# A change to a kernel

A Trainium2 kernel in raw Bass. Each change is traced through the code before it is run; then its result is given, and at the end why.

## The inputs

From the reference program:

~~~python
kernel_name = 'mk_dlrm_tower_d1_rec_r8_9a1bc7'
~~~

The reference program's inputs, by name, type and shape:

~~~text
dense_ctx: float32 [1024, 16]
ids: int32 [1024, 32]
tbl_0: float32 [125000, 16]
tbl_1: float32 [12500, 16]
tbl_2: float32 [125000, 16]
tbl_3: float32 [1000, 16]
tbl_4: float32 [1250, 16]
tbl_5: float32 [1250, 16]
tbl_6: float32 [1000, 16]
tbl_7: float32 [12500, 16]
tbl_8: float32 [12500, 16]
tbl_9: float32 [125000, 16]
tbl_10: float32 [12500, 16]
tbl_11: float32 [1250, 16]
tbl_12: float32 [12500, 16]
tbl_13: float32 [12500, 16]
tbl_14: float32 [125000, 16]
tbl_15: float32 [125000, 16]
tbl_16: float32 [1250, 16]
tbl_17: float32 [1000, 16]
tbl_18: float32 [12500, 16]
tbl_19: float32 [12500, 16]
tbl_20: float32 [12500, 16]
tbl_21: float32 [125000, 16]
tbl_22: float32 [1000, 16]
tbl_23: float32 [1000, 16]
tbl_24: float32 [125000, 16]
tbl_25: float32 [125000, 16]
tbl_26: float32 [1000, 16]
tbl_27: float32 [1000, 16]
tbl_28: float32 [1000, 16]
tbl_29: float32 [125000, 16]
tbl_30: float32 [1250, 16]
tbl_31: float32 [1000, 16]
W_top1: float32 [208, 512]
b_top1: float32 [512]
W_top2: float32 [512, 256]
b_top2: float32 [256]
W_top3: float32 [256, 1]
L0_rec_W0: float32 [32, 32, 64]
L0_rec_W1: float32 [32, 64, 64]
L0_rec_W2: float32 [32, 64, 64]
~~~

## The kernel

This version passes the check below.

~~~python
from contextlib import ExitStack
import concourse.bass as bass
from concourse import mybir
F32 = mybir.dt.float32
BF16 = mybir.dt.bfloat16
I32 = mybir.dt.int32
ALU = mybir.AluOpType
ACT = mybir.ActivationFunctionType
AXX = mybir.AxisListType.X
P = 128
BATCH, FIELDS, DIM, UNITS = 1024, 32, 16, 64
QUADS = 4
PAIRS = 16
JS = BATCH // PAIRS // QUADS
GCOLS = JS * DIM
COLS = QUADS * GCOLS
HALF = COLS // 2
ROWS = HALF // DIM
SUMS = 5
SQ = 2 * SUMS
TS, SS = FIELDS // 4, UNITS // 32
RING = 4
BANKS = 4
GATHERED = 16 * JS
REPLICATED = 16 * 4
STACKED = 16 * QUADS
LOOPS = (PAIRS - 2) // 2
MLP1, MLP2 = 512, 256
def cin_tower(nc, ids, base, table, pick, w0_ab, w0, w1, w2, dense, wt1, bt1, wt2, bt2, wt3, out):
    ctx = ExitStack()
    with ctx:
        def sb(name, shape, dt=F32):
            return ctx.enter_context(nc.sbuf_tensor(name, shape, dt))
        def sem(name):
            return ctx.enter_context(nc.semaphore(name))
        ids_sb = sb("ids_sb", [P, BATCH // QUADS], I32)
        base_sb = sb("base_sb", [P, 1], I32)
        rows_sb = sb("rows_sb", [P, BATCH // QUADS], I32)
        emb = [sb(f"emb{b}", [P, GCOLS]) for b in range(2)]
        rest = sb("rest", [P, GCOLS])
        split = sb("split", [P, 3, GCOLS], BF16)
        stack = [sb(f"stack{b}", [3 * FIELDS, COLS], BF16) for b in range(2)]
        xrep = [sb(f"xrep{b}", [P, TS, COLS]) for b in range(2)]
        x_dram = nc.dram_tensor("x_scratch", (2, FIELDS, COLS), F32, kind="Internal").ap()
        pick_sb = sb("pick_sb", [3 * FIELDS, SUMS * P], BF16)
        w0_sb = sb("w0_sb", [P, SUMS, UNITS])
        w1_sb = sb("w1_sb", [P, TS, SS, UNITS])
        w2_sb = sb("w2_sb", [P, TS, SS, UNITS])
        squares = sb("squares", [P, SUMS, COLS])
        prod = [sb(f"prod{r}", [P, SS, COLS]) for r in range(RING)]
        y = [sb(f"y{n}", [P, HALF]) for n in range(3)]
        yrep1 = sb("yrep1", [P, SS, COLS])
        yrep2 = [sb(f"yrep2_{b}", [P, SS, COLS]) for b in range(2)]
        zt = sb("zt", [P, 3, PAIRS * ROWS])
        pick_f = prod[0][0:3 * FIELDS, 0, 0:SUMS * P]
        w0_a = prod[1][:, 0, 0:4 * UNITS]
        w0_b = prod[1][:, 0, 4 * UNITS:8 * UNITS]
        w0_diag = prod[1][0:FIELDS, 1, 0:UNITS]
        w0_rsum = prod[1][0:FIELDS, 1, UNITS:2 * UNITS]
        w0_csum = prod[1][0:FIELDS, 1, 2 * UNITS:3 * UNITS]
        w0_rows = prod[2][0:FIELDS, :, :].rearrange("m s n -> m (s n)")
        w0_cols = prod[3][0:FIELDS, :, :].rearrange("m s n -> m (s n)")
        wt1_sb = sb("wt1_sb", [P, 3, MLP1])
        wtd_sb = sb("wtd_sb", [DIM, MLP1])
        wt2_sb = sb("wt2_sb", [P, MLP1 // P, MLP2])
        wt3_sb = sb("wt3_sb", [P, MLP2 // P])
        bt1_sb = sb("bt1_sb", [P, MLP1 // P])
        bt2_sb = sb("bt2_sb", [P, MLP2 // P])
        dense_sb = sb("dense_sb", [DIM, 2, PAIRS * ROWS])
        h1 = xrep[0][:, 0:4, :].rearrange("p k (c n) -> p k c n", c=2)
        h2 = xrep[1][:, 0:2, :].rearrange("p k (c n) -> p k c n", c=2)
        score = yrep1[0:1, 0, :]
        acc = [ctx.enter_context(nc.psum_tensor(f"acc{n}", [P, HALF], F32)) for n in range(3)]
        sums = [ctx.enter_context(nc.psum_tensor(f"sums{n}", [P, HALF], F32)) for n in range(BANKS)]
        ids_in = sem("ids_in")
        rows_ready = sem("rows_ready")
        gathered = [sem(f"gathered{b}") for b in range(2)]
        split_step = sem("split_step")
        stack_in = [sem(f"stack_in{b}") for b in range(2)]
        x_stored = [sem(f"x_stored{b}") for b in range(2)]
        xrep_in = [[sem(f"xrep_in{b}_{t}") for t in range(TS)] for b in range(2)]
        pick_in = sem("pick_in")
        pick_ready = sem("pick_ready")
        w0_in = sem("w0_in")
        w0_step = sem("w0_step")
        w12_in = sem("w12_in")
        mlp_in = sem("mlp_in")
        sums_ready = sem("sums_ready")
        squared = sem("squared")
        layer0_done = sem("layer0_done")
        relued = [sem(f"relued{n}") for n in range(3)]
        reduced = [sem(f"reduced{n}") for n in range(3)]
        yrep1_in = sem("yrep1_in")
        yrep2_in = [sem(f"yrep2_in{b}") for b in range(2)]
        prod_ready = sem("prod_ready")
        prod_used = sem("prod_used")
        h1_done = sem("h1_done")
        h1_ready = sem("h1_ready")
        h2_done = sem("h2_done")
        h2_ready = sem("h2_ready")
        y_done = sem("y_done")
        y_ready = sem("y_ready")
        out_stored = sem("out_stored")
        def uses(half, par, ahead):
            return half + (par + ahead) // 2 + 1
        block = ctx.enter_context(nc.Block())
        @block.gpsimd
        def _(pool):
            pool.wait_ge(ids_in, 32)
            nc.gpsimd.tensor_tensor(rows_sb[:], ids_sb[:], base_sb[:].to_broadcast([P, BATCH // QUADS]),
                                    ALU.add).then_inc(rows_ready, 1)
            pool.wait_ge(rows_ready, 1)
            for p in range(PAIRS):
                par = p % 2
                if p >= 2:
                    pool.wait_ge(x_stored[par], 16 * (p // 2))
                    pool.wait_ge(split_step, 4 * (p - 1))
                for j in range(JS):
                    nc.gpsimd.indirect_dma_start(
                        emb[par][:, j * DIM:j * DIM + DIM], None, table,
                        bass.IndirectOffsetOnAxis(ap=rows_sb[:, JS * p + j:JS * p + j + 1], axis=0),
                    ).then_inc(gathered[par], 16)
                now = emb[par][:]
                pool.wait_ge(gathered[par], GATHERED * (p // 2 + 1))
                if p >= 1:
                    pool.wait_ge(stack_in[1 - par], STACKED * ((p + 1) // 2))
                nc.gpsimd.tensor_copy(split[:, 0, :], now).then_inc(split_step, 1)
                pool.wait_ge(split_step, 4 * p + 1)
                nc.gpsimd.tensor_tensor(rest[:], now, split[:, 0, :], ALU.subtract).then_inc(split_step, 1)
                pool.wait_ge(split_step, 4 * p + 2)
                nc.gpsimd.tensor_copy(split[:, 1, :], rest[:]).then_inc(split_step, 1)
                pool.wait_ge(split_step, 4 * p + 3)
                nc.gpsimd.tensor_tensor(split[:, 2, :], rest[:], split[:, 1, :], ALU.subtract).then_inc(split_step, 1)
        @block.sync
        def _(sp):
            def store_x(p, par, half):
                sp.wait_ge(gathered[par], GATHERED * (half + 1))
                sp.dma_start(x_dram[par].rearrange("m (q x) -> q m x", q=QUADS), emb[par][:]
                             ).then_inc(x_stored[par], 16)
            def load_stack(p, par, half):
                sp.wait_ge(split_step, 4 * p + 4)
                for q in range(QUADS):
                    sp.dma_start(stack[par][:, GCOLS * q:GCOLS * q + GCOLS],
                                 split[FIELDS * q:FIELDS * q + FIELDS, :, :]).then_inc(stack_in[par], 16)
            def load_xrep(p, par, half, before):
                sp.wait_ge(x_stored[par], 16 * (half + 1))
                sp.nop(nofuse=True)
                for t in range(TS):
                    if before is not None:
                        sp.wait_ge(prod_ready, before + t + 1)
                    src = x_dram[par:par + 1, 4 * t:4 * t + 4, :].to_broadcast([32, 4, COLS])
                    sp.dma_start(xrep[par][:, t, :], src).then_inc(xrep_in[par][t], 16)
            sp.dma_start(ids_sb[:], ids).then_inc(ids_in, 16)
            sp.dma_start(base_sb[:], base).then_inc(ids_in, 16)
            sp.dma_start(w0_a, w0_ab[:, 0, :]).then_inc(w0_in, 16)
            sp.dma_start(w0_b, w0_ab[:, 1, :]).then_inc(w0_in, 16)
            sp.dma_start(w0_diag, bass.AP(w0.tensor, w0.offset, [[(FIELDS + 1) * UNITS, FIELDS], [1, UNITS]])
                         ).then_inc(w0_in, 16)
            sp.dma_start(w0_rows, w0.rearrange("m h k -> m (h k)")).then_inc(w0_in, 16)
            sp.dma_start(w0_cols.rearrange("h (m k) -> h m k", k=UNITS), w0.rearrange("m h k -> h m k")
                         ).then_inc(w0_in, 16)
            store_x(0, 0, 0)
            load_stack(0, 0, 0)
            load_xrep(0, 0, 0, None)
            store_x(1, 1, 0)
            load_stack(1, 1, 0)
            load_xrep(1, 1, 0, None)
            sp.wait_ge(prod_ready, TS)
            store_x(2, 0, 1)
            load_stack(2, 0, 1)
            with sp.Fori(0, LOOPS - 1) as i:
                for par in (1, 0):
                    p = 2 * i + 2 - par
                    half = i + 1 - par
                    load_xrep(p + 1, 1 - par, half + par, 16 * p)
                    store_x(p + 2, par, half + 1)
                    load_stack(p + 2, par, half + 1)
            p = PAIRS - 3
            load_xrep(p + 1, 0, p // 2 + 1, 16 * p)
            store_x(p + 2, 1, p // 2 + 1)
            load_stack(p + 2, 1, p // 2 + 1)
            p = PAIRS - 2
            load_xrep(p + 1, 1, p // 2, 16 * p)
            sp.wait_ge(y_ready, 1)
            sp.dma_start(out, score).then_inc(out_stored, 16)
            sp.wait_ge(out_stored, 16)
        @block.scalar
        def _(act):
            def replicate(dst, src, arrived):
                pitch = src.ap[0][0]
                for s in range(SS):
                    for c in range(2):
                        act.dma_start(dst[:, s, HALF * c:HALF * c + HALF],
                                      bass.AP(src.tensor, src.offset + (UNITS * c + 32 * s) * pitch,
                                              [[pitch, 32], [0, 4], [1, HALF]])).then_inc(arrived, 16)
            def squares_of(p, par):
                if not (isinstance(p, int) and p < 1):
                    act.wait_ge(layer0_done, p)
                for i in range(SQ):
                    k, c = i // 2, i % 2
                    n = P if k < SUMS - 1 else FIELDS
                    act.wait_ge(sums_ready, SQ * p + i + 1)
                    nc.scalar.activation(squares[0:n, k, HALF * c:HALF * c + HALF],
                                         sums[(SQ * par + i) % BANKS][0:n, :], ACT.Square).then_inc(squared, 1)
            def relu0(p):
                act.wait_ge(layer0_done, p + 1)
                if not (isinstance(p, int) and p < 1):
                    act.wait_ge(reduced[0], p)
                    act.wait_ge(yrep1_in, REPLICATED * p)
                nc.scalar.activation(y[0][:], acc[0][:], ACT.Relu).then_inc(relued[0], 1)
                act.wait_ge(relued[0], p + 1)
                if not (isinstance(p, int) and p < 1):
                    act.wait_ge(prod_ready, 16 * (p - 1) if not (isinstance(p, int) and p == 1) else TS)
                replicate(yrep1, y[0][:], yrep1_in)
            def relu1(p, par, half):
                act.wait_ge(prod_used, 16 * p if not (isinstance(p, int) and p < 1) else TS)
                if not (isinstance(p, int) and p < 1):
                    act.wait_ge(reduced[1], p)
                    act.wait_ge(yrep2_in[1 - par], REPLICATED * uses(half, par, -1))
                nc.scalar.activation(y[1][:], acc[1][:], ACT.Relu).then_inc(relued[1], 1)
                act.wait_ge(relued[1], p + 1)
                if not (isinstance(p, int) and p < 2):
                    act.wait_ge(prod_ready, 16 * p - 8)
                replicate(yrep2[par], y[1][:], yrep2_in[par])
            def relu2(p, used):
                act.wait_ge(prod_used, used)
                if not (isinstance(p, int) and p < 1):
                    act.wait_ge(reduced[2], p)
                nc.scalar.activation(y[2][:], acc[2][:], ACT.Relu).then_inc(relued[2], 1)
            act.dma_start(pick_f, pick).then_inc(pick_in, 16)
            act.dma_start(w1_sb[:].rearrange("p t s k -> p (t s k)"), w1).then_inc(w12_in, 16)
            act.dma_start(w2_sb[:].rearrange("p t s k -> p (t s k)"), w2).then_inc(w12_in, 16)
            for c in range(2):
                act.dma_start(wt1_sb[UNITS * c:UNITS * c + UNITS],
                              wt1[0:3 * UNITS].rearrange("(l k) n -> k l n", k=UNITS)).then_inc(mlp_in, 16)
            act.dma_start(wtd_sb[:], wt1[3 * UNITS:3 * UNITS + DIM]).then_inc(mlp_in, 16)
            act.dma_start(wt2_sb[:], wt2.rearrange("(t p) n -> p t n", p=P)).then_inc(mlp_in, 16)
            act.dma_start(wt3_sb[:], wt3).then_inc(mlp_in, 16)
            act.dma_start(bt1_sb[:], bt1).then_inc(mlp_in, 16)
            act.dma_start(bt2_sb[:], bt2).then_inc(mlp_in, 16)
            act.dma_start(dense_sb[:].rearrange("f c n -> f (c n)"), dense).then_inc(mlp_in, 16)
            squares_of(0, 0)
            relu0(0)
            squares_of(1, 1)
            relu1(0, 0, 0)
            relu0(1)
            with act.Fori(0, LOOPS) as i:
                for par in (1, 0):
                    p = 2 * i + 2 - par
                    half = i + 1 - par
                    squares_of(p + 1, 1 - par)
                    relu1(p, par, half)
                    relu0(p + 1)
                    relu2(p - 1, 16 * p + 8)
            last = PAIRS - 1
            relu1(last, 1, last // 2)
            relu2(last - 1, 16 * last + 8)
            relu2(last, 16 * last + 16)
            act.wait_ge(mlp_in, 16 * 8)
            for m in range(MLP1 // P):
                for c in range(2):
                    act.wait_ge(h1_done, 2 * m + c + 1)
                    nc.scalar.activation(h1[:, m, c, :], (acc + sums)[(2 * m + c) % 6][:], ACT.Relu,
                                         bias=bt1_sb[:, m:m + 1]).then_inc(h1_ready, 1)
            for m in range(MLP2 // P):
                for c in range(2):
                    act.wait_ge(h2_done, 2 * m + c + 1)
                    nc.scalar.activation(h2[:, m, c, :], (acc + sums)[(2 + 2 * m + c) % 6][:], ACT.Relu,
                                         bias=bt2_sb[:, m:m + 1]).then_inc(h2_ready, 1)
            act.wait_ge(y_done, 1)
            for c in range(2):
                last_copy = nc.scalar.copy(score[:, HALF * c:HALF * c + HALF], acc[c][0:1, :])
            last_copy.then_inc(y_ready, 1)
        @block.vector
        def _(dve):
            def products(at, t, xr, yr):
                if not (isinstance(at, int) and at < RING):
                    dve.wait_ge(prod_used, at - RING + 1)
                nc.vector.tensor_tensor(prod[t % RING][:], xr[:, t:t + 1, :].to_broadcast([P, SS, COLS]), yr[:],
                                        ALU.mult).then_inc(prod_ready, 1)
            def reduce_d(n, p):
                dve.wait_ge(relued[n], p + 1)
                nc.vector.tensor_reduce(zt[:, n, bass.ds(p * ROWS, ROWS)],
                                        y[n][:].rearrange("p (r d) -> p r d", d=DIM), AXX,
                                        ALU.add).then_inc(reduced[n], 1)
            def layer1(p, par, half, at, y2=True):
                dve.wait_ge(yrep1_in, REPLICATED * (p + 1))
                for t in range(TS):
                    dve.wait_ge(xrep_in[par][t], 16 * (half + 1))
                    products(at + t, t, xrep[par], yrep1)
                    if t == 2 and y2:
                        reduce_d(2, p - 2)
            def layer2(p, par, half, at, y1, y0):
                dve.wait_ge(yrep2_in[par], REPLICATED * (half + 1))
                for t in range(TS):
                    products(at + t, t, xrep[par], yrep2[par])
                    if t == 1 and y1 is not None:
                        reduce_d(1, y1)
                    if t == 5 and y0 is not None:
                        reduce_d(0, y0)
            dve.wait_ge(pick_in, 16)
            nc.vector.tensor_copy(pick_sb[:], pick_f).then_inc(pick_ready, 1)
            dve.wait_ge(w0_in, 16 * 5)
            pairs_w = w0_sb[:, 0:4, :].rearrange("p u k -> p (u k)")
            diag_w = w0_sb[0:FIELDS, 4, :]
            nc.vector.tensor_tensor(w0_a, w0_a, w0_b, ALU.add).then_inc(w0_step, 1)
            nc.vector.tensor_reduce(w0_rsum, w0_rows.rearrange("m (h k) -> m k h", k=UNITS), AXX,
                                    ALU.add).then_inc(w0_step, 1)
            nc.vector.tensor_reduce(w0_csum, w0_cols.rearrange("h (m k) -> h k m", k=UNITS), AXX,
                                    ALU.add).then_inc(w0_step, 1)
            dve.wait_ge(w0_step, 3)
            nc.vector.tensor_scalar_mul(pairs_w, w0_a, 0.5).then_inc(w0_step, 1)
            nc.vector.tensor_tensor(w0_rsum, w0_rsum, w0_csum, ALU.add).then_inc(w0_step, 1)
            dve.wait_ge(w0_step, 5)
            nc.vector.tensor_scalar_mul(w0_sb[96:128, 3, :], w0_sb[96:128, 3, :], 0.5).then_inc(w0_step, 1)
            nc.vector.tensor_scalar_mul(w0_rsum, w0_rsum, -0.5).then_inc(w0_step, 1)
            dve.wait_ge(w0_step, 7)
            nc.vector.scalar_tensor_tensor(out=diag_w, in0=w0_diag, scalar=2.0, in1=w0_rsum, op0=ALU.mult,
                                           op1=ALU.add).then_inc(w0_step, 1)
            dve.wait_ge(w0_step, 8)
            reduce_d(0, 0)
            layer1(0, 0, 0, 0, y2=False)
            reduce_d(1, 0)
            reduce_d(0, 1)
            layer1(1, 1, 0, TS, y2=False)
            layer2(0, 0, 0, 2 * TS, 1, 2)
            layer1(2, 0, 1, 3 * TS)
            layer2(1, 1, 0, 4 * TS, 2, 3)
            with dve.Fori(1, LOOPS) as i:
                for par in (1, 0):
                    p = 2 * i + 2 - par
                    half = i + 1 - par
                    layer1(p, par, half, 16 * p - 8)
                    layer2(p - 1, 1 - par, half + par - 1, 16 * p, p, p + 1)
            last = PAIRS - 1
            layer1(last, 1, last // 2, 16 * last - 8)
            layer2(last - 1, 0, last // 2, 16 * last, last, None)
            dve.wait_ge(yrep2_in[1], REPLICATED * (last // 2 + 1))
            for t in range(TS):
                products(16 * last + 8 + t, t, xrep[1], yrep2[1])
                if t == 2:
                    reduce_d(2, last - 1)
            reduce_d(2, last)
        @block.tensor
        def _(pe):
            def pair_sums(p, par, k):
                for c in range(2):
                    i = 2 * k + c
                    if not (isinstance(p, int) and SQ * p + i < BANKS):
                        pe.wait_ge(squared, SQ * p + i - BANKS + 1)
                    n = P if k < SUMS - 1 else FIELDS
                    nc.tensor.matmul(sums[(SQ * par + i) % BANKS][0:n, :], pick_sb[:, P * k:P * k + n],
                                     stack[par][:, HALF * c:HALF * c + HALF], start=True,
                                     stop=True).then_inc(sums_ready, 1)
            def layer0(p, k):
                if k == 0 and not (isinstance(p, int) and p < 1):
                    pe.wait_ge(relued[0], p)
                pe.wait_ge(squared, SQ * p + 2 * k + 2)
                n = P if k < SUMS - 1 else FIELDS
                for c in range(2):
                    mm = nc.tensor.matmul(acc[0][UNITS * c:UNITS * c + UNITS, :], w0_sb[0:n, k, :],
                                          squares[0:n, k, HALF * c:HALF * c + HALF], start=(k == 0),
                                          stop=(k == SUMS - 1))
                if k == SUMS - 1:
                    mm.then_inc(layer0_done, 1)
            def contract(at, t, w, to):
                pe.wait_ge(prod_ready, at + t + 1)
                for s in range(SS):
                    for c in range(2):
                        mm = nc.tensor.matmul(to[UNITS * c:UNITS * c + UNITS, :], w[:, t, s, :],
                                              prod[t % RING][:, s, HALF * c:HALF * c + HALF],
                                              start=(t == 0 and s == 0), stop=(t == TS - 1 and s == SS - 1))
                    if s == SS - 1:
                        mm.then_inc(prod_used, 1)
            def layer1(p, at, par_next):
                if not (isinstance(p, int) and p < 1):
                    pe.wait_ge(relued[1], p)
                for t in range(TS):
                    contract(at, t, w1_sb, acc[1])
                    if t == 0 and par_next is not None:
                        pe.wait_ge(stack_in[par_next[0]], STACKED * par_next[1])
                    if t < SUMS and par_next is not None:
                        pair_sums(p + 1, par_next[0], t)
            def layer2(p, at, next_pair):
                if not (isinstance(p, int) and p < 1):
                    pe.wait_ge(relued[2], p)
                for t in range(TS):
                    contract(at, t, w2_sb, acc[2])
                    if next_pair is not None:
                        for k in ((0, 1), (2, 3), (4,))[t] if t < 3 else ():
                            layer0(next_pair, k)
            pe.wait_ge(pick_ready, 1)
            pe.wait_ge(stack_in[0], STACKED)
            pe.wait_ge(w0_step, 8)
            for k in range(SUMS):
                pair_sums(0, 0, k)
                if k:
                    layer0(0, k - 1)
            layer0(0, SUMS - 1)
            pe.wait_ge(w12_in, 32)
            layer1(0, 0, (1, 1))
            for k in range(SUMS):
                layer0(1, k)
            layer1(1, TS, (0, 2))
            layer2(0, 2 * TS, 2)
            layer1(2, 3 * TS, (1, 2))
            layer2(1, 4 * TS, 3)
            with pe.Fori(1, LOOPS) as i:
                for par in (1, 0):
                    p = 2 * i + 2 - par
                    half = i + 1 - par
                    layer1(p, 16 * p - 8, (1 - par, uses(half, par, 1)))
                    layer2(p - 1, 16 * p, p + 1)
            last = PAIRS - 1
            layer1(last, 16 * last - 8, None)
            layer2(last - 1, 16 * last, None)
            layer2(last, 16 * last + 8, None)
            banks = acc + sums
            pe.wait_ge(mlp_in, 16 * 8)
            pe.wait_ge(relued[2], PAIRS)
            for n in range(3):
                pe.wait_ge(reduced[n], PAIRS)
            for m in range(MLP1 // P):
                for n in range(4):
                    for c in range(2):
                        i = 2 * m + c
                        if n == 0 and i >= 6:
                            pe.wait_ge(h1_ready, i - 5)
                        lhs = wt1_sb[UNITS * c:UNITS * c + UNITS, n] if n < 3 else wtd_sb[:]
                        rhs = zt[UNITS * c:UNITS * c + UNITS, n, :] if n < 3 else dense_sb[:, c, :]
                        mm = nc.tensor.matmul(banks[i % 6][:], lhs[:, P * m:P * m + P], rhs, start=(n == 0),
                                              stop=(n == 3))
                        if n == 3:
                            mm.then_inc(h1_done, 1)
            for m in range(MLP2 // P):
                for c in range(2):
                    i = 2 * m + c
                    pe.wait_ge(h1_ready, 7 + c)
                    for k in range(MLP1 // P):
                        mm = nc.tensor.matmul(banks[(2 + i) % 6][:], wt2_sb[:, k, P * m:P * m + P], h1[:, k, c, :],
                                              start=(k == 0), stop=(k == MLP1 // P - 1))
                    mm.then_inc(h2_done, 1)
            pe.wait_ge(h2_ready, 4)
            for c in range(2):
                for k in range(MLP2 // P):
                    mm = nc.tensor.matmul(acc[c][0:1, :], wt3_sb[:, k:k + 1], h2[:, k, c, :], start=(k == 0),
                                          stop=(k == MLP2 // P - 1))
            mm.then_inc(y_done, 1)
def kernel(**inputs):
    import numpy as np
    import concourse.bacc as bacc
    from concourse.bass_utils import run_bass_kernel_spmd
    x = {k: np.asarray(v) for k, v in inputs.items()}
    tables = [x[f"tbl_{f}"] for f in range(FIELDS)]
    starts = np.cumsum([0] + [t.shape[0] for t in tables[:-1]]).astype(np.int32)
    pick = np.zeros((FIELDS, 3, SUMS, P), np.float32)
    m = np.arange(FIELDS)
    first, second = [], []
    for u in range(4):
        for i in range(4):
            h = (m + 4 * u + i + 1) % FIELDS
            pick[m, :, u, FIELDS * i + m] = 1.0
            pick[h, :, u, FIELDS * i + m] = 1.0
            first.append(m)
            second.append(h)
    pick[m, :, 4, m] = 1.0
    first, second = np.concatenate(first), np.concatenate(second)
    w0 = x["L0_rec_W0"]
    w0_ab = np.stack([w0[first, second], w0[second, first]]).reshape(2, 4, P, UNITS).transpose(2, 0, 1, 3)
    def product_weights(w):
        return w.reshape(TS, 4, SS, 32, UNITS).transpose(3, 1, 0, 2, 4).reshape(P, TS * SS * UNITS)
    arrays = {
        "ids": x["ids"].reshape(BATCH // QUADS, P).T,
        "base": np.tile(starts, QUADS).reshape(P, 1),
        "table": np.concatenate(tables, axis=0),
        "pick": pick.reshape(3 * FIELDS, SUMS * P),
        "w0_ab": w0_ab.reshape(P, 2, 4 * UNITS),
        "w0": w0,
        "w1": product_weights(x["L0_rec_W1"]),
        "w2": product_weights(x["L0_rec_W2"]),
        "dense": x["dense_ctx"].reshape(PAIRS, JS, 2, 2, DIM).transpose(4, 2, 0, 3, 1).reshape(DIM, BATCH),
        "wt1": x["W_top1"],
        "bt1": x["b_top1"].reshape(MLP1 // P, P).T,
        "wt2": x["W_top2"],
        "bt2": x["b_top2"].reshape(MLP2 // P, P).T,
        "wt3": x["W_top3"].reshape(MLP2 // P, P).T,
    }
    arrays = {k: np.ascontiguousarray(v) for k, v in arrays.items()}
    nc = bacc.Bacc("TRN2", target_bir_lowering=False, num_devices=1)
    args = [nc.dram_tensor(f"in_{k}", v.shape, mybir.dt.from_np(v.dtype), kind="ExternalInput").ap()
            for k, v in arrays.items()]
    out = nc.dram_tensor("out_score", (1, BATCH), F32, kind="ExternalOutput").ap()
    cin_tower(nc, *args, out)
    got = run_bass_kernel_spmd(nc, [{f"in_{k}": v for k, v in arrays.items()}], core_ids=[0]).results[0]["out_score"]
    return got.reshape(2, PAIRS, 2, JS).transpose(1, 3, 0, 2).reshape(BATCH, 1)
~~~

## The check

Each version is built for the chip and then run in the instruction-level simulator with its race detector on. The run must end, and the outputs must be finite and agree with the reference within bounds. A version can fail by a data race, a semaphore race, a deadlock, NaN or inf, wrong values, a read of memory that it has not written, or a refusal by the build. The simulator fills memory that was never written with NaN and refuses most reads of bytes that still belong to an earlier tile. The race detector takes semaphore waits and drains, with what follows from them, as order. Queue order serves between TensorE's matmuls and transposes, except in the row-tile case below; on another engine it does not order a compute instruction's write after an earlier compute instruction's read, whatever the distance. It also counts as data races, when nothing orders them, two engines on one PSUM bank and 32-partition quadrant, reads included; two matmuls from different row tiles of one tiling mode into one bank and quadrant; and two Pool instructions in which different Q7 cores both read or both write the same 16 partitions, the cores being counted from each operand's start partition. A wait on an engine's compute instruction covers its earlier compute instructions. Most reads of SBUF or PSUM bytes last written under another tensor's name are refused, padding included.

## Change 1, to the kernel above

~~~diff
--- before.py
+++ after.py
@@ -20,12 +20,13 @@
 SQ = 2 * SUMS
 TS, SS = FIELDS // 4, UNITS // 32
 RING = 4
-BANKS = 4
+BANKS = 2
 GATHERED = 16 * JS
 REPLICATED = 16 * 4
 STACKED = 16 * QUADS
 LOOPS = (PAIRS - 2) // 2
 MLP1, MLP2 = 512, 256
+GROUP = 2 * BATCH // PAIRS
 def cin_tower(nc, ids, base, table, pick, w0_ab, w0, w1, w2, dense, wt1, bt1, wt2, bt2, wt3, out):
     ctx = ExitStack()
     with ctx:
@@ -36,10 +37,8 @@
         ids_sb = sb("ids_sb", [P, BATCH // QUADS], I32)
         base_sb = sb("base_sb", [P, 1], I32)
         rows_sb = sb("rows_sb", [P, BATCH // QUADS], I32)
-        emb = [sb(f"emb{b}", [P, GCOLS]) for b in range(2)]
-        rest = sb("rest", [P, GCOLS])
-        split = sb("split", [P, 3, GCOLS], BF16)
-        stack = [sb(f"stack{b}", [3 * FIELDS, COLS], BF16) for b in range(2)]
+        emb = [sb(f"emb{b}", [P, 3, GCOLS]) for b in range(2)]
+        stack = [sb(f"stack{b}", [3 * FIELDS, COLS]) for b in range(2)]
         xrep = [sb(f"xrep{b}", [P, TS, COLS]) for b in range(2)]
         x_dram = nc.dram_tensor("x_scratch", (2, FIELDS, COLS), F32, kind="Internal").ap()
         pick_sb = sb("pick_sb", [3 * FIELDS, SUMS * P], BF16)
@@ -51,7 +50,7 @@
         y = [sb(f"y{n}", [P, HALF]) for n in range(3)]
         yrep1 = sb("yrep1", [P, SS, COLS])
         yrep2 = [sb(f"yrep2_{b}", [P, SS, COLS]) for b in range(2)]
-        zt = sb("zt", [P, 3, PAIRS * ROWS])
+        zt = sb("zt", [P, 3, PAIRS, ROWS])
         pick_f = prod[0][0:3 * FIELDS, 0, 0:SUMS * P]
         w0_a = prod[1][:, 0, 0:4 * UNITS]
         w0_b = prod[1][:, 0, 4 * UNITS:8 * UNITS]
@@ -60,21 +59,24 @@
         w0_csum = prod[1][0:FIELDS, 1, 2 * UNITS:3 * UNITS]
         w0_rows = prod[2][0:FIELDS, :, :].rearrange("m s n -> m (s n)")
         w0_cols = prod[3][0:FIELDS, :, :].rearrange("m s n -> m (s n)")
-        wt1_sb = sb("wt1_sb", [P, 3, MLP1])
-        wtd_sb = sb("wtd_sb", [DIM, MLP1])
+        wt1_sb = sb("wt1_sb", [P, 2, MLP1])
         wt2_sb = sb("wt2_sb", [P, MLP1 // P, MLP2])
         wt3_sb = sb("wt3_sb", [P, MLP2 // P])
         bt1_sb = sb("bt1_sb", [P, MLP1 // P])
         bt2_sb = sb("bt2_sb", [P, MLP2 // P])
-        dense_sb = sb("dense_sb", [DIM, 2, PAIRS * ROWS])
-        h1 = xrep[0][:, 0:4, :].rearrange("p k (c n) -> p k c n", c=2)
-        h2 = xrep[1][:, 0:2, :].rearrange("p k (c n) -> p k c n", c=2)
-        score = yrep1[0:1, 0, :]
+        feat = sb("feat", [P, 2, GROUP])
+        h1 = sb("h1", [P, MLP1 // P, GROUP])
+        h2 = sb("h2", [P, MLP2 // P, GROUP])
+        score = sb("score", [1, BATCH])
         acc = [ctx.enter_context(nc.psum_tensor(f"acc{n}", [P, HALF], F32)) for n in range(3)]
         sums = [ctx.enter_context(nc.psum_tensor(f"sums{n}", [P, HALF], F32)) for n in range(BANKS)]
+        h1_acc = ctx.enter_context(nc.psum_tensor("h1_acc", [P, MLP1 // P, GROUP], F32))
+        h2_acc = ctx.enter_context(nc.psum_tensor("h2_acc", [P, 4, GROUP], F32))
+        score_acc = ctx.enter_context(nc.psum_tensor("score_acc", [P, 4, GROUP], F32))
         ids_in = sem("ids_in")
         rows_ready = sem("rows_ready")
         gathered = [sem(f"gathered{b}") for b in range(2)]
+        split_first = sem("split_first")
         split_step = sem("split_step")
         stack_in = [sem(f"stack_in{b}") for b in range(2)]
         x_stored = [sem(f"x_stored{b}") for b in range(2)]
@@ -94,15 +96,18 @@
         yrep2_in = [sem(f"yrep2_in{b}") for b in range(2)]
         prod_ready = sem("prod_ready")
         prod_used = sem("prod_used")
+        feat_in = sem("feat_in")
         h1_done = sem("h1_done")
         h1_ready = sem("h1_ready")
         h2_done = sem("h2_done")
         h2_ready = sem("h2_ready")
-        y_done = sem("y_done")
-        y_ready = sem("y_ready")
+        score_done = sem("score_done")
+        score_ready = sem("score_ready")
         out_stored = sem("out_stored")
         def uses(half, par, ahead):
             return half + (par + ahead) // 2 + 1
+        def upper(x):
+            return x.bitcast(BF16)[:, 1::2]
         block = ctx.enter_context(nc.Block())
         @block.gpsimd
         def _(pool):
@@ -114,34 +119,33 @@
                 par = p % 2
                 if p >= 2:
                     pool.wait_ge(x_stored[par], 16 * (p // 2))
-                    pool.wait_ge(split_step, 4 * (p - 1))
+                    pool.wait_ge(stack_in[par], STACKED * (p // 2))
                 for j in range(JS):
                     nc.gpsimd.indirect_dma_start(
-                        emb[par][:, j * DIM:j * DIM + DIM], None, table,
+                        emb[par][:, 0, j * DIM:j * DIM + DIM], None, table,
                         bass.IndirectOffsetOnAxis(ap=rows_sb[:, JS * p + j:JS * p + j + 1], axis=0),
                     ).then_inc(gathered[par], 16)
-                now = emb[par][:]
-                pool.wait_ge(gathered[par], GATHERED * (p // 2 + 1))
                 if p >= 1:
-                    pool.wait_ge(stack_in[1 - par], STACKED * ((p + 1) // 2))
-                nc.gpsimd.tensor_copy(split[:, 0, :], now).then_inc(split_step, 1)
-                pool.wait_ge(split_step, 4 * p + 1)
-                nc.gpsimd.tensor_tensor(rest[:], now, split[:, 0, :], ALU.subtract).then_inc(split_step, 1)
-                pool.wait_ge(split_step, 4 * p + 2)
-                nc.gpsimd.tensor_copy(split[:, 1, :], rest[:]).then_inc(split_step, 1)
-                pool.wait_ge(split_step, 4 * p + 3)
-                nc.gpsimd.tensor_tensor(split[:, 2, :], rest[:], split[:, 1, :], ALU.subtract).then_inc(split_step, 1)
+                    pool.wait_ge(gathered[par], GATHERED * (p // 2 + 1))
+                    for part in range(2):
+                        if part == 1:
+                            pool.wait_ge(split_step, 2 * p - 1)
+                        nc.gpsimd.tensor_tensor(emb[par][:, part + 1, :], emb[par][:, part, :],
+                                                upper(emb[par][:, part, :]), ALU.subtract).then_inc(split_step, 1)
         @block.sync
         def _(sp):
             def store_x(p, par, half):
                 sp.wait_ge(gathered[par], GATHERED * (half + 1))
-                sp.dma_start(x_dram[par].rearrange("m (q x) -> q m x", q=QUADS), emb[par][:]
+                sp.dma_start(x_dram[par].rearrange("m (q x) -> q m x", q=QUADS), emb[par][:, 0, :]
                              ).then_inc(x_stored[par], 16)
             def load_stack(p, par, half):
-                sp.wait_ge(split_step, 4 * p + 4)
+                if isinstance(p, int) and p < 1:
+                    sp.wait_ge(split_first, 2)
+                else:
+                    sp.wait_ge(split_step, 2 * p)
                 for q in range(QUADS):
                     sp.dma_start(stack[par][:, GCOLS * q:GCOLS * q + GCOLS],
-                                 split[FIELDS * q:FIELDS * q + FIELDS, :, :]).then_inc(stack_in[par], 16)
+                                 emb[par][FIELDS * q:FIELDS * q + FIELDS, :, :]).then_inc(stack_in[par], 16)
             def load_xrep(p, par, half, before):
                 sp.wait_ge(x_stored[par], 16 * (half + 1))
                 sp.nop(nofuse=True)
@@ -150,6 +154,25 @@
                         sp.wait_ge(prod_ready, before + t + 1)
                     src = x_dram[par:par + 1, 4 * t:4 * t + 4, :].to_broadcast([32, 4, COLS])
                     sp.dma_start(xrep[par][:, t, :], src).then_inc(xrep_in[par][t], 16)
+            def load_z01(g):
+                for n in range(2):
+                    for c in range(2):
+                        sp.dma_start(feat[UNITS * n:UNITS * n + UNITS, 0, :].rearrange(
+                            "k (p c r) -> k c p r", p=2, c=2)[:, c],
+                            zt[UNITS * c:UNITS * c + UNITS, n, bass.ds(2 * g, 2), :]).then_inc(feat_in, 16)
+            def load_z2(g):
+                for c in range(2):
+                    sp.dma_start(feat[0:UNITS, 1, :].rearrange("k (p c r) -> k c p r", p=2, c=2)[:, c],
+                                 zt[UNITS * c:UNITS * c + UNITS, 2, bass.ds(2 * g, 2), :]).then_inc(feat_in, 16)
+                sp.dma_start(feat[UNITS:UNITS + DIM, 1, :], dense[:, bass.ds(g * GROUP, GROUP)]).then_inc(feat_in, 16)
+            def load_features(g):
+                sp.wait_ge(reduced[2], 2 * g + 2)
+                sp.nop(nofuse=True)
+                if not (isinstance(g, int) and g < 1):
+                    sp.wait_ge(h1_done, g)
+                    sp.nop(nofuse=True)
+                load_z01(g)
+                load_z2(g)
             sp.dma_start(ids_sb[:], ids).then_inc(ids_in, 16)
             sp.dma_start(base_sb[:], base).then_inc(ids_in, 16)
             sp.dma_start(w0_a, w0_ab[:, 0, :]).then_inc(w0_in, 16)
@@ -168,21 +191,35 @@
             sp.wait_ge(prod_ready, TS)
             store_x(2, 0, 1)
             load_stack(2, 0, 1)
-            with sp.Fori(0, LOOPS - 1) as i:
+            for p in (1, 2):
+                load_xrep(p + 1, 1 - p % 2, (p + 1) // 2, 16 * p)
+                store_x(p + 2, p % 2, p // 2 + 1)
+                load_stack(p + 2, p % 2, p // 2 + 1)
+            with sp.Fori(1, LOOPS - 1) as i:
                 for par in (1, 0):
                     p = 2 * i + 2 - par
                     half = i + 1 - par
                     load_xrep(p + 1, 1 - par, half + par, 16 * p)
                     store_x(p + 2, par, half + 1)
                     load_stack(p + 2, par, half + 1)
+                    if par == 1:
+                        load_features(i - 1)
             p = PAIRS - 3
             load_xrep(p + 1, 0, p // 2 + 1, 16 * p)
             store_x(p + 2, 1, p // 2 + 1)
             load_stack(p + 2, 1, p // 2 + 1)
+            load_features(PAIRS // 2 - 3)
             p = PAIRS - 2
             load_xrep(p + 1, 1, p // 2, 16 * p)
-            sp.wait_ge(y_ready, 1)
-            sp.dma_start(out, score).then_inc(out_stored, 16)
+            load_features(PAIRS // 2 - 2)
+            g = PAIRS // 2 - 1
+            sp.wait_ge(reduced[1], PAIRS)
+            sp.wait_ge(h1_done, g)
+            load_z01(g)
+            sp.wait_ge(reduced[2], PAIRS)
+            load_z2(g)
+            sp.wait_ge(score_ready, PAIRS // 2)
+            sp.dma_start(out, score[:]).then_inc(out_stored, 16)
             sp.wait_ge(out_stored, 16)
         @block.scalar
         def _(act):
@@ -227,50 +264,67 @@
                 if not (isinstance(p, int) and p < 1):
                     act.wait_ge(reduced[2], p)
                 nc.scalar.activation(y[2][:], acc[2][:], ACT.Relu).then_inc(relued[2], 1)
+            def rectify_h1(g):
+                act.wait_ge(h1_done, g + 1)
+                if not (isinstance(g, int) and g < 1):
+                    act.wait_ge(h2_done, g)
+                for m in range(MLP1 // P):
+                    nc.scalar.activation(h1[:, m, :], h1_acc[:, m, :], ACT.Relu,
+                                         bias=bt1_sb[:, m:m + 1]).then_inc(h1_ready, 1)
+            def rectify_h2(g):
+                act.wait_ge(h2_done, g + 1)
+                if not (isinstance(g, int) and g < 1):
+                    act.wait_ge(score_done, g)
+                for m in range(MLP2 // P):
+                    nc.scalar.activation(h2[:, m, :], h2_acc[:, m, :], ACT.Relu,
+                                         bias=bt2_sb[:, m:m + 1]).then_inc(h2_ready, 1)
+            def keep_score(g):
+                act.wait_ge(score_done, g + 1)
+                nc.scalar.copy(score[:, bass.ds(g * GROUP, GROUP)], score_acc[0:1, 0, :]).then_inc(score_ready, 1)
             act.dma_start(pick_f, pick).then_inc(pick_in, 16)
             act.dma_start(w1_sb[:].rearrange("p t s k -> p (t s k)"), w1).then_inc(w12_in, 16)
             act.dma_start(w2_sb[:].rearrange("p t s k -> p (t s k)"), w2).then_inc(w12_in, 16)
-            for c in range(2):
-                act.dma_start(wt1_sb[UNITS * c:UNITS * c + UNITS],
-                              wt1[0:3 * UNITS].rearrange("(l k) n -> k l n", k=UNITS)).then_inc(mlp_in, 16)
-            act.dma_start(wtd_sb[:], wt1[3 * UNITS:3 * UNITS + DIM]).then_inc(mlp_in, 16)
+            act.dma_start(wt1_sb[:, 0, :], wt1[0:P]).then_inc(mlp_in, 16)
+            act.dma_start(wt1_sb[0:UNITS + DIM, 1, :], wt1[P:P + UNITS + DIM]).then_inc(mlp_in, 16)
             act.dma_start(wt2_sb[:], wt2.rearrange("(t p) n -> p t n", p=P)).then_inc(mlp_in, 16)
             act.dma_start(wt3_sb[:], wt3).then_inc(mlp_in, 16)
             act.dma_start(bt1_sb[:], bt1).then_inc(mlp_in, 16)
             act.dma_start(bt2_sb[:], bt2).then_inc(mlp_in, 16)
-            act.dma_start(dense_sb[:].rearrange("f c n -> f (c n)"), dense).then_inc(mlp_in, 16)
             squares_of(0, 0)
             relu0(0)
             squares_of(1, 1)
             relu1(0, 0, 0)
             relu0(1)
-            with act.Fori(0, LOOPS) as i:
+            for p in (1, 2):
+                squares_of(p + 1, 1 - p % 2)
+                relu1(p, p % 2, p // 2)
+                relu0(p + 1)
+                relu2(p - 1, 16 * p + 8)
+            act.wait_ge(mlp_in, 16 * 6)
+            with act.Fori(1, LOOPS) as i:
                 for par in (1, 0):
                     p = 2 * i + 2 - par
                     half = i + 1 - par
                     squares_of(p + 1, 1 - par)
+                    if par == 0:
+                        rectify_h1(i - 1)
                     relu1(p, par, half)
                     relu0(p + 1)
+                    if par == 0:
+                        rectify_h2(i - 1)
+                        keep_score(i - 1)
                     relu2(p - 1, 16 * p + 8)
             last = PAIRS - 1
+            g = PAIRS // 2 - 2
             relu1(last, 1, last // 2)
+            rectify_h1(g)
             relu2(last - 1, 16 * last + 8)
+            rectify_h2(g)
+            keep_score(g)
             relu2(last, 16 * last + 16)
-            act.wait_ge(mlp_in, 16 * 8)
-            for m in range(MLP1 // P):
-                for c in range(2):
-                    act.wait_ge(h1_done, 2 * m + c + 1)
-                    nc.scalar.activation(h1[:, m, c, :], (acc + sums)[(2 * m + c) % 6][:], ACT.Relu,
-                                         bias=bt1_sb[:, m:m + 1]).then_inc(h1_ready, 1)
-            for m in range(MLP2 // P):
-                for c in range(2):
-                    act.wait_ge(h2_done, 2 * m + c + 1)
-                    nc.scalar.activation(h2[:, m, c, :], (acc + sums)[(2 + 2 * m + c) % 6][:], ACT.Relu,
-                                         bias=bt2_sb[:, m:m + 1]).then_inc(h2_ready, 1)
-            act.wait_ge(y_done, 1)
-            for c in range(2):
-                last_copy = nc.scalar.copy(score[:, HALF * c:HALF * c + HALF], acc[c][0:1, :])
-            last_copy.then_inc(y_ready, 1)
+            rectify_h1(g + 1)
+            rectify_h2(g + 1)
+            keep_score(g + 1)
         @block.vector
         def _(dve):
             def products(at, t, xr, yr):
@@ -280,7 +334,7 @@
                                         ALU.mult).then_inc(prod_ready, 1)
             def reduce_d(n, p):
                 dve.wait_ge(relued[n], p + 1)
-                nc.vector.tensor_reduce(zt[:, n, bass.ds(p * ROWS, ROWS)],
+                nc.vector.tensor_reduce(zt[:, n, bass.ds(p, 1), :].rearrange("u o r -> u (o r)"),
                                         y[n][:].rearrange("p (r d) -> p r d", d=DIM), AXX,
                                         ALU.add).then_inc(reduced[n], 1)
             def layer1(p, par, half, at, y2=True):
@@ -318,6 +372,13 @@
             nc.vector.scalar_tensor_tensor(out=diag_w, in0=w0_diag, scalar=2.0, in1=w0_rsum, op0=ALU.mult,
                                            op1=ALU.add).then_inc(w0_step, 1)
             dve.wait_ge(w0_step, 8)
+            for part in range(2):
+                if part == 0:
+                    dve.wait_ge(gathered[0], GATHERED)
+                else:
+                    dve.wait_ge(split_first, 1)
+                nc.vector.tensor_tensor(emb[0][:, part + 1, :], emb[0][:, part, :], upper(emb[0][:, part, :]),
+                                        ALU.subtract).then_inc(split_first, 1)
             reduce_d(0, 0)
             layer1(0, 0, 0, 0, y2=False)
             reduce_d(1, 0)
@@ -350,7 +411,7 @@
                         pe.wait_ge(squared, SQ * p + i - BANKS + 1)
                     n = P if k < SUMS - 1 else FIELDS
                     nc.tensor.matmul(sums[(SQ * par + i) % BANKS][0:n, :], pick_sb[:, P * k:P * k + n],
-                                     stack[par][:, HALF * c:HALF * c + HALF], start=True,
+                                     upper(stack[par][:, HALF * c:HALF * c + HALF]), start=True,
                                      stop=True).then_inc(sums_ready, 1)
             def layer0(p, k):
                 if k == 0 and not (isinstance(p, int) and p < 1):
@@ -372,7 +433,29 @@
                                               start=(t == 0 and s == 0), stop=(t == TS - 1 and s == SS - 1))
                     if s == SS - 1:
                         mm.then_inc(prod_used, 1)
-            def layer1(p, at, par_next):
+            def hidden1(g):
+                pe.wait_ge(feat_in, 16 * 7 * (g + 1))
+                for m in range(MLP1 // P):
+                    for k, n in ((0, P), (1, UNITS + DIM)):
+                        mm = nc.tensor.matmul(h1_acc[:, m, :], wt1_sb[0:n, k, P * m:P * m + P], feat[0:n, k, :],
+                                              start=(k == 0), stop=(k == 1))
+                mm.then_inc(h1_done, 1)
+            def hidden2(g):
+                pe.wait_ge(h1_ready, MLP1 // P * (g + 1))
+                for m in range(MLP2 // P):
+                    for k in range(MLP1 // P):
+                        mm = nc.tensor.matmul(h2_acc[:, m, :], wt2_sb[:, k, P * m:P * m + P], h1[:, k, :],
+                                              start=(k == 0), stop=(k == MLP1 // P - 1))
+                mm.then_inc(h2_done, 1)
+            def scores(g):
+                pe.wait_ge(h2_ready, MLP2 // P * (g + 1))
+                if not (isinstance(g, int) and g < 1):
+                    pe.wait_ge(score_ready, g)
+                for k in range(MLP2 // P):
+                    mm = nc.tensor.matmul(score_acc[0:1, 0, :], wt3_sb[:, k:k + 1], h2[:, k, :], start=(k == 0),
+                                          stop=(k == MLP2 // P - 1))
+                mm.then_inc(score_done, 1)
+            def layer1(p, at, par_next, group=None):
                 if not (isinstance(p, int) and p < 1):
                     pe.wait_ge(relued[1], p)
                 for t in range(TS):
@@ -381,7 +464,9 @@
                         pe.wait_ge(stack_in[par_next[0]], STACKED * par_next[1])
                     if t < SUMS and par_next is not None:
                         pair_sums(p + 1, par_next[0], t)
-            def layer2(p, at, next_pair):
+                    if t == 5 and group is not None:
+                        hidden1(group)
+            def layer2(p, at, next_pair, group=None):
                 if not (isinstance(p, int) and p < 1):
                     pe.wait_ge(relued[2], p)
                 for t in range(TS):
@@ -389,6 +474,10 @@
                     if next_pair is not None:
                         for k in ((0, 1), (2, 3), (4,))[t] if t < 3 else ():
                             layer0(next_pair, k)
+                    if t == 3 and group is not None:
+                        hidden2(group)
+                    if t == 5 and group is not None:
+                        scores(group)
             pe.wait_ge(pick_ready, 1)
             pe.wait_ge(stack_in[0], STACKED)
             pe.wait_ge(w0_step, 8)
@@ -405,47 +494,21 @@
             layer2(0, 2 * TS, 2)
             layer1(2, 3 * TS, (1, 2))
             layer2(1, 4 * TS, 3)
+            pe.wait_ge(mlp_in, 16 * 6)
             with pe.Fori(1, LOOPS) as i:
                 for par in (1, 0):
                     p = 2 * i + 2 - par
                     half = i + 1 - par
-                    layer1(p, 16 * p - 8, (1 - par, uses(half, par, 1)))
-                    layer2(p - 1, 16 * p, p + 1)
+                    group = i - 1 if par == 0 else None
+                    layer1(p, 16 * p - 8, (1 - par, uses(half, par, 1)), group)
+                    layer2(p - 1, 16 * p, p + 1, group)
             last = PAIRS - 1
-            layer1(last, 16 * last - 8, None)
-            layer2(last - 1, 16 * last, None)
+            layer1(last, 16 * last - 8, None, last // 2 - 1)
+            layer2(last - 1, 16 * last, None, last // 2 - 1)
             layer2(last, 16 * last + 8, None)
-            banks = acc + sums
-            pe.wait_ge(mlp_in, 16 * 8)
-            pe.wait_ge(relued[2], PAIRS)
-            for n in range(3):
-                pe.wait_ge(reduced[n], PAIRS)
-            for m in range(MLP1 // P):
-                for n in range(4):
-                    for c in range(2):
-                        i = 2 * m + c
-                        if n == 0 and i >= 6:
-                            pe.wait_ge(h1_ready, i - 5)
-                        lhs = wt1_sb[UNITS * c:UNITS * c + UNITS, n] if n < 3 else wtd_sb[:]
-                        rhs = zt[UNITS * c:UNITS * c + UNITS, n, :] if n < 3 else dense_sb[:, c, :]
-                        mm = nc.tensor.matmul(banks[i % 6][:], lhs[:, P * m:P * m + P], rhs, start=(n == 0),
-                                              stop=(n == 3))
-                        if n == 3:
-                            mm.then_inc(h1_done, 1)
-            for m in range(MLP2 // P):
-                for c in range(2):
-                    i = 2 * m + c
-                    pe.wait_ge(h1_ready, 7 + c)
-                    for k in range(MLP1 // P):
-                        mm = nc.tensor.matmul(banks[(2 + i) % 6][:], wt2_sb[:, k, P * m:P * m + P], h1[:, k, c, :],
-                                              start=(k == 0), stop=(k == MLP1 // P - 1))
-                    mm.then_inc(h2_done, 1)
-            pe.wait_ge(h2_ready, 4)
-            for c in range(2):
-                for k in range(MLP2 // P):
-                    mm = nc.tensor.matmul(acc[c][0:1, :], wt3_sb[:, k:k + 1], h2[:, k, c, :], start=(k == 0),
-                                          stop=(k == MLP2 // P - 1))
-            mm.then_inc(y_done, 1)
+            hidden1(last // 2)
+            hidden2(last // 2)
+            scores(last // 2)
 def kernel(**inputs):
     import numpy as np
     import concourse.bacc as bacc
@@ -478,7 +541,7 @@
         "w0": w0,
         "w1": product_weights(x["L0_rec_W1"]),
         "w2": product_weights(x["L0_rec_W2"]),
-        "dense": x["dense_ctx"].reshape(PAIRS, JS, 2, 2, DIM).transpose(4, 2, 0, 3, 1).reshape(DIM, BATCH),
+        "dense": x["dense_ctx"].reshape(PAIRS, JS, QUADS, DIM).transpose(3, 0, 2, 1).reshape(DIM, BATCH),
         "wt1": x["W_top1"],
         "bt1": x["b_top1"].reshape(MLP1 // P, P).T,
         "wt2": x["W_top2"],
@@ -492,4 +555,4 @@
     out = nc.dram_tensor("out_score", (1, BATCH), F32, kind="ExternalOutput").ap()
     cin_tower(nc, *args, out)
     got = run_bass_kernel_spmd(nc, [{f"in_{k}": v for k, v in arrays.items()}], core_ids=[0]).results[0]["out_score"]
-    return got.reshape(2, PAIRS, 2, JS).transpose(1, 3, 0, 2).reshape(BATCH, 1)
+    return got.reshape(PAIRS, QUADS, JS).transpose(0, 2, 1).reshape(BATCH, 1)
~~~

### Trace

1. The diff in order:
   - `BANKS` goes from 4 to 2, and `GROUP` = 2·1024/16 = 128 is new.
   - `emb` becomes [P,3,256] fp32, `stack` becomes fp32, and `rest` and `split` go.
   - `zt` becomes [P,3,16,32], `wt1_sb` becomes [P,2,512], and `feat`, `h1`, `h2`, `score` are new SBUF tensors.
   - PSUM gains `h1_acc`, `h2_acc`, `score_acc`. Semaphores `split_first`, `feat_in`, `score_done`, `score_ready` are new, and `upper` is a strided bf16 view.
   - Pool splits pairs 1 to 15, DVE splits pair 0.
   - SP peels p=1,2 and gains `load_features`.
   - ACT gains `rectify_h1`, `rectify_h2`, `keep_score` in the loop and tail; the old MLP tail goes.
   - DVE's `reduce_d` output is reshaped.
   - PE gains `hidden1`, `hidden2`, `scores` inside `layer1` and `layer2`; the old MLP goes.
   - The host reorders dense and output.

2. Space. PSUM: acc 3, sums 2, and three tensors of 4·128·4 = 2048 B, one bank each, making 8. SBUF per partition comes to about 199,200 B (xrep 65,536, prod 32,768, squares 20,480, yrep 24,576, the rest smaller) against about 212,990. It fits.

3. Split arithmetic. `upper` takes odd bf16 elements, the high halves of the fp32 words, so each part is truncated to 8 significant bits. Three parts carry the 24-bit significand. `stack` row 3m+part matches `pick.reshape(3 * FIELDS, ...)`. The matmul has bf16 on both sides with a stride-2 moving operand, which is legal.

4. Does anything overwrite `emb[0]` at p=2 while it is still read? Pool waits `x_stored[0]` ≥ 16 and `stack_in[0]` ≥ 64. The stack load was issued after `split_first` ≥ 2, so DVE's reads are covered too. At p=3, `stack_in[1]` ≥ 64 follows `split_step` ≥ 2, covering Pool's own reads, so the removed `split_step` wait is replaced. Within p, part 1 waits `split_step` ≥ 2p-1: at p=1 that is 1, at p=15 it is 29. Both match two increments per pair from p=1.

5. `stack` reuse: `load_stack(2)` follows `sp.wait_ge(prod_ready, TS)`. Product 7 needed `prod_used` ≥ 4, which lies behind `pair_sums(0)` on PE. Later reloads trail by more than a pair.

6. Two `sums` banks: `pair_sums(p+1)` waits `squared` ≥ 10(p+1)+i-1, the read of the same bank two matmuls before. 10·par is even, so the bank is i%2 every time. ACT enters `squares_of(p+1)` after `relu2(p-2)`, whose `prod_used` target 16p-8 is already met when PE starts `layer1(p)`. No cycle there.

7. SP peel: p=1 gives `load_xrep(2,0,1,16)`, `store_x(3,1,1)`; p=2 gives `load_xrep(3,1,1,32)`, `store_x(4,0,2)`. Both equal the old trip i=0.

8. Features: the loop gives g=0..4, the tail 5, 6, 7. Group g needs `reduced[2]` ≥ 2g+2; for g=0 that reduction is in DVE `layer1(3)`, and the z0 and z1 reductions precede it on DVE. For g=7 z01 waits `reduced[1]` ≥ 16 and `reduce_d(0,15)` came earlier. Seven DMAs give 112 per group, matching `16 * 7 * (g + 1)`. The overwrite of `feat` waits `h1_done` ≥ g, so increments of two groups do not mix.

9. Layout: feat column = 64·p + 32·c + r with r = 16·(q%2)+j, hence 64p+16q+j. Dense is transposed to (dim, pair, q, j) and the output is read as (pair, q, j). They agree. `wt1` rows 0:128 and 128:208 match z0/z1 and z2/dense. `mlp_in` receives six DMAs, and both engines wait 96.

10. PSUM and SBUF reuse in the MLP: `hidden1(g)` into `h1_acc` follows `hidden2(g-1)`'s wait `h1_ready` ≥ 4g on PE. `hidden2(g)` follows `scores(g-1)`'s wait `h2_ready` ≥ 2g. `scores(g)` waits `score_ready` ≥ g. ACT's writes of `h1` and `h2` wait `h2_done` ≥ g and `score_done` ≥ g. The four groups in `h1_acc`'s bank are finished one at a time; a later start clears bits, not data.

11. Can ACT and PE block each other in the loop? Take i=1, par=0, p=4, g=0.
   - PE: `layer1(4)` does `hidden1(0)` at t=5. `layer2(3)` does `hidden2(0)` at t=3 (needs `h1_ready` 4) and `scores(0)` at t=5 (needs `h2_ready` 2).
   - ACT: `squares_of(5)`, `rectify_h1(0)`, `relu1(4)` (`prod_used` 64), `relu0(5)` (`layer0_done` 6, given at t=2), `rectify_h2(0)`, `keep_score(0)`, then `relu2(3, 72)`.
   
   The wait for `prod_used` 72 comes after `rectify_h2`. PE at t=5 therefore gets its 2. The middle trips and the last one (i=6, p=14, g=5) have the same order, ending with `h2_ready` = 12.

12. Is that order kept in the tail? ACT after the loop, last=15, g=6:
   `relu1(last, 1, last // 2)` waits `prod_used` ≥ 240, met at the end of PE `layer1(15)`, which holds `hidden1(6)`; SP loads its features once `reduced[2]` ≥ 14, given in DVE `layer1(15)` at t=2.
   `rectify_h1(g)` raises `h1_ready` to 28.
   `relu2(last - 1, 16 * last + 8)` waits `prod_used` ≥ 248.
   Only then come `rectify_h2(g)` and `keep_score(g)`.

13. PE at that point runs `layer2(last - 1, 16 * last, None, last // 2 - 1)`, at=240, group=6. `prod_used` entering is 8·30 = 240. Trips t=0..3 bring 244, and `hidden2(6)` passes with `h1_ready` 28. Trips t=4 and t=5 bring 246. Then `if t == 5 and group is not None: scores(group)` executes `pe.wait_ge(h2_ready, MLP2 // P * (g + 1))` = 14. `h2_ready` stands at 12 and only `rectify_h2(6)` on ACT raises it.

14. Could anything else free either side? `prod_used` is raised only by `contract`; the last two units (247, 248) are t=6 and t=7, behind the blocked wait in PE's stream. `h2_ready` is raised only in `rectify_h2`, behind ACT's wait for 248. DVE and SP increment neither. ACT waits 248 with 246 present and PE waits 14 with 12 present, on every schedule.

15. Remaining places: the `reduce_d` slice is [P,32] as before. `feat[0:80,1]` is fully written before it is read. `score` is read only after `score_ready` ≥ 8. Nothing earlier looks wrong.

16. Forecast: the splits, buffers and loop order hold, while the peeled ACT tail puts `relu2(14)` ahead of `rectify_h2(6)`, against PE's `scores(6)` at t=5. The run should stop with ACT and PE waiting on each other.

Verdict before the run: it deadlocks (chance of passing: 3 in 100).

### Result

The version deadlocked.

~~~text
DeadlockException: Deadlock detected!
simulate(): machine quiescent with 13 timeline(s) still parked — deadlock:
  Core 0: PE waits for ACT, ACT waits for PE.
  The program has branches, so an instruction said to be still to come may never run.
  Core 0: PE is stuck at I-2938 (EventSemaphore, just before kernel.py:455): h2_ready (Sem150) is 12 and must be >= 14. ACT I-1637 (Activation, kernel.py:279) would add 1, but comes 3 instructions after I-1633, where ACT is stuck; 3 more instructions would add to it.
  Core 0: ACT is stuck at I-1633 (EventSemaphore, just before kernel.py:266): prod_used (Sem145) is 246 and must be >= 248. PE I-2945 (Matmult, kernel.py:431) would add 1, but comes 6 instruc
~~~

## Trying a fix

Steps 12 to 14 found this fault. The message matches them: PE is stuck on `h2_ready` at 12 of 14 in `scores(6)`, and ACT on `prod_used` at 246 of 248 in `relu2(last - 1, 16 * last + 8)`. With PE's order as it is, `rectify_h2(g)` has to precede that wait; `keep_score(g)` can go with it, as in the loop. The message is cut.

~~~diff
--- before.py
+++ after.py
@@ -319,7 +319,7 @@
             relu1(last, 1, last // 2)
             rectify_h1(g)
-            relu2(last - 1, 16 * last + 8)
             rectify_h2(g)
             keep_score(g)
+            relu2(last - 1, 16 * last + 8)
             relu2(last, 16 * last + 16)
             rectify_h1(g + 1)
~~~

PE finishes `hidden2(6)` at t=3, so `rectify_h2(6)` can raise `h2_ready` to 14. Then `scores(6)` feeds `keep_score(6)`, and t=6 and t=7 bring `prod_used` to 248 for `relu2(14)`. PE needs `relued[2]` of 15 only on entering `layer2(15)`. No count or space changes. The remaining risk is a race or wrong value in group 7 or the output, which the deadlock kept from being checked. Chance of passing: 88 in 100.

The patched version passed the check.

The run confirms that the reordered tail completes, and that the check finds no race and no wrong value in group 7 or the output; the patched version was not run on a chip. The patch cures the fault by removing the cycle. It gives up no part of the change, since the two calls that now precede `relu2(14)` need only PE work that precedes the last product of `layer2(14)`. The code shows no other place to mend.

## Why change 1 failed

The rule comes from the code and the message: each engine's stream blocks at its wait, so a wait must not stand before an increment that the other engine needs on its way to satisfying that wait. Before the change, both streams reached the MLP after the last pair, so no MLP wait fell between two products. No timing frees either side, so a chip would hang too (not run); the Trainium skill's hang page names unsatisfiable semaphore waits as a cause.

The trace in hindsight. The forecast was right. Steps 12 to 14 decided it, and their counts recount correctly; step 11 correctly shows why the loop trips escape the cycle. The patched version's pass leaves the space total, the splits, the feature layout and the bank reuse without a fault in the simulator.

To carry over. When work on two engines is interleaved and the last trips are peeled by hand, check the tail's order separately from the loop's: for each wait, list which increments the other engine must still make and what that engine waits for before them.
